# A change to a kernel

A Trainium2 kernel in raw Bass for eight cores. Each change is traced through the code before it is run; then its result is given, and at the end why.

## The inputs

From the reference program:

~~~python
kernel_name = 'mk_sandwich_d1_jaxref_1024_9f6f2f'
~~~

The reference program's inputs, by name, type and shape, before any split over the cores:

~~~text
L0_attn_x: float32 [8, 2048, 1024]
L0_attn_ln1_w: float32 [1024]
L0_attn_ln1_b: float32 [1024]
L0_attn_Wqk: float32 [256, 1024]
L0_attn_bqk: float32 [256]
L0_attn_Wv: float32 [2048, 1024]
L0_attn_bv: float32 [2048]
L0_attn_Wg: float32 [2048, 1024]
L0_attn_bg: float32 [2048]
L0_attn_Wo: float32 [1024, 2048]
L0_attn_bo: float32 [1024]
L0_attn_ln2_w: float32 [1024]
L0_attn_ln2_b: float32 [1024]
L0_attn_gamma: float32 [4, 256]
L0_attn_beta: float32 [4, 256]
L0_attn_pos_emb: float32 [65]
L0_ffn_W_fc: float32 [4096, 1024]
L0_ffn_b_fc: float32 [4096]
L0_ffn_A_fc: float32 [16, 1024]
L0_ffn_B_fc: float32 [4096, 16]
L0_ffn_W_proj: float32 [1024, 4096]
L0_ffn_b_proj: float32 [1024]
L0_ffn_A_proj: float32 [16, 4096]
L0_ffn_B_proj: float32 [1024, 16]
~~~

## The kernel

This version passes the check below. Parts that the changes do not touch are left out, as marked.

~~~python
import math
import numpy as np
import concourse.bass as bass
import concourse.mybir as mybir
from concourse.bass_utils import run_bass_kernel_spmd
F32 = mybir.dt.float32
BF16 = mybir.dt.bfloat16
AX = mybir.AxisListType.X
AF = mybir.ActivationFunctionType
OP = mybir.AluOpType
NCORES = 8
T = 2048
D = 1024
DQK = 256
E = 2048
FF = 4096
G = 64
NT = T // 128
ND = D // 128
NF = FF // 128
EPS = 1e-5
PI = math.pi
INV2PI = 1.0 / (2.0 * PI)
PI_LO = float(np.nextafter(np.float32(np.pi), np.float32(0.0)))
LORA_SCALING = 2.0
MAGIC = float(1.5 * 2 ** 23)
PORD = list(range(16, 20)) + list(range(24, 32)) + list(range(16)) + \
    list(range(20, 24))
HEAD_ORDER = (3, 0, 2, 1)
def proj_after(o1):
    return o1 >= 4 and o1 % 3 != 0
NP1 = sum(proj_after(o) for o in range(NF))
GATE_ORDER = [(g, k, e)
              for g, k in ((0, 0), (0, 1), (1, 0), (0, 2), (1, 1), (0, 3),
                           (1, 2), (1, 3), (2, 0), (2, 1), (2, 2), (2, 3),
                           (3, 0), (3, 1), (3, 2), (3, 3))
              for e in range(4)]
GATE_AT = {it: n for n, it in enumerate(GATE_ORDER)}
GATE_FILL = ((32, 34, 46), (46, 48, 59), (59, 61, 62), (62, 64, 64))
def gates_beside(k):
    if k == 0:
        return []
    return [(0, k - 1, e) for e in range(4)] + \
        ([(1, k - 2, e) for e in range(4)] if k > 1 else [])
def y_count(k, c):
    return c // 2 + 1 if k == 0 else 8 * k - 4 + c + 1
LN_STEPS = NT + 3
def ln_slots(i):
    return (0 if i < NT else 1 if i < NT + 2 else 2), min(max(i, 1), 3)
class Count:
    def __init__(self):
        self.n = 0
    def up(self):
        self.n += 1
        return 1
def build_nc():
    nc = bass.Bass("TRN2", target_bir_lowering=False)
    dr = lambda name, shape, dt, kind: nc.dram_tensor(name, shape, dt, kind=kind).ap()
    x_h = dr("x", [T, D], F32, "ExternalInput")
    wqk_h = dr("wqk", [128, 8 * DQK], F32, "ExternalInput")
    wv_h = dr("wv", [4, 128, 8 * 512], F32, "ExternalInput")
    wg_h = dr("wg", [4, 128, 8 * 512], F32, "ExternalInput")
# ... lines 63 to 76 left out
    scr_q = nc.dram_tensor("scr_q", [2, 128], F32, kind="Internal").ap()
    x2_scr = nc.dram_tensor("scr_x2", [T, D], BF16, kind="Internal").ap()
    KB = 1024
    RU = 16512
    RW = RU + 64 * KB
    RY = RW + 64 * KB
    RX = RY + 32 * KB
    RS = RX + 16 * KB
    RC = RS + 16 * KB
    def at(name, cols, dt, offset):
        return nc.alloc_sbuf_tensor_at(name, [128, cols], dt, offset=offset)
    U = at("U", 32768, BF16, RU)
    H = at("H", 32768, BF16, RU)
    TAB = at("TAB", 32768, BF16, RU)
    ZX = at("ZX", 32768, BF16, RU)
    ANG = at("ANG", 16384, F32, RU)
    TABv = TAB[:, :].rearrange("p (k s c) -> p k s c", k=4, s=16)
    ANGv = ANG[:, :].rearrange("p (k s c) -> p k s c", k=4, s=8)
    TURN = ANGv[:, :, 2, :]
    RND = ANGv[:, :, 3, :]
    M1 = TABv[:, 0:2, 15, :]
    M2 = TABv[:, 2:4, 15, :]
    def u_at(k, ei):
        return U[:, (k * 16 + ei) * 512:(k * 16 + ei + 1) * 512]
    def zx_at(t):
        i = t % 8
        o = ((i // 2) * 16 + 11 + 2 * (i % 2)) * 512
        return ZX[:, o:o + 1024]
    V = at("V", 8192, BF16, RW)
    WA = at("WA", 4096, BF16, RW + 16 * KB)
    WC = at("WC", 4096, BF16, RW + 24 * KB)
    LKT = at("LKT", 4096, BF16, RW + 32 * KB)
    WB = at("WB", 4096, BF16, RW + 40 * KB)
    LQ = at("LQ", 4096, BF16, RW + 48 * KB)
    ATT = at("ATT", 2048, BF16, RW + 56 * KB)
    LINKV = at("LINKV", 1024, BF16, RW + 60 * KB)
    WQK = at("WQK", 2048, BF16, RW + 60 * KB)
    XB = at("XB", 3 * 1024, BF16, RW)
    ZT = [at("ZT%d" % i, 1024, BF16, RW + o * KB)
          for i, o in enumerate((6, 8, 56))]
    OL = at("OL", 1024, BF16, RW + 10 * KB)
    Z2 = at("Z2", 2 * 1024, BF16, RW + 12 * KB)
    WF = WB
    WOL = at("WOL", 4096, BF16, RW + 32 * KB)
    WPJ = at("WPJ", 32 * 1024, BF16, RW)
    WPX = at("WPX", 4 * 1024, BF16, RX)
    WOX = at("WOX", 8 * 1024, BF16, RX)
    def wpj_at(f):
        if 20 <= f < 24:
            return WPX[:, (f - 20) * 1024:(f - 19) * 1024]
        return WPJ[:, f * 1024:(f + 1) * 1024]
    def wo_at(ei):
        if ei < 8:
            return WOX[:, ei * 1024:(ei + 1) * 1024]
        w = WC if ei < 12 else WOL
        return w[:, (ei % 4) * 1024:(ei % 4 + 1) * 1024]
    Y = at("Y", 16384, BF16, RY)
    OUT = at("OUT", 2 * 1024, F32, RY)
    X2T = at("X2T", 2 * 1024, BF16, RY + 8 * KB)
    def y_at(h, c, lo, n):
        o = (h * 8 + c) * 1024 + lo
        return Y[:, o:o + n]
    QK = at("QK", 2 * 1024, BF16, RX)
    UB = at("UB", 2 * 1024, BF16, RX + 4 * KB)
    LKF = at("LKF", 1024, BF16, RX + 8 * KB)
    QQ = at("QQ", 1024, BF16, RX + 10 * KB)
    QKK = at("QKK", 1024, BF16, RX + 12 * KB)
    SQ = at("SQ", 256, F32, RX + 14 * KB)
    BPJ = at("BPJ", 1024, BF16, RX + 8 * KB)
    APJ = at("APJ", 1024, BF16, RX + 10 * KB)
    BPJF = at("BPJF", 1024, F32, RX + 12 * KB)
    STG = at("STG", 4 * 1024, F32, RS)
    def stg_at(n):
        return STG[:, (n % 4) * 1024:(n % 4 + 1) * 1024]
    pos = [RC]
    def const(name, cols, dt):
        size = cols * (4 if dt == F32 else 2)
        t = at(name, cols, dt, pos[0])
        pos[0] += (size + 31) // 32 * 32
        return t
# ... lines 157 to 159 left out
    BRW = const("BRW", 1024, BF16)
    BV = at("BV", E, BF16, pos[0])
    BFCT = const("BFCT", 2048, BF16)
    AFC = const("AFC", 256, BF16)
    IDON = const("IDON", 256, BF16)
    IDENT = IDON[:, 0:128]
    ONES = IDON[:, 128:256]
    COLS = const("COLS", 146, F32)
    LN1W = COLS[:, 0:8]
    LN1B = COLS[:, 8:16]
    GAMT = COLS[:, 16:24]
    BETT = COLS[:, 24:32]
    BQK = COLS[:, 32:34]
    BGC = COLS[:, 34:50]
    BFCC = COLS[:, 50:82]
    BIAS64 = COLS[:, 82:146]
    PIDX = const("PIDX", 1, F32)
    FREQ = const("FREQ", 1, F32)
    HPI = const("HPI", 1, F32)
    EPSC = const("EPSC", 1, F32)
    E16 = const("E16", 1, F32)
    NE16 = const("NE16", 1, F32)
    PSC = const("PSC", 1, F32)
    ST6 = const("ST6", 4 * 12, F32)
    MV = const("MV", 2 * 8, F32)
    VR = const("VR", 2 * 4, F32)
    RV = const("RV", 2 * 4, F32)
    LA = const("LA", 2 * 4, F32)
    LB = const("LB", 2 * 4, F32)
    NM = const("NM", 2 * 4, F32)
    NHALF = const("NHALF", 4, F32)
    MXP = const("MXP", 64, F32)
    MXC = const("MXC", 2, F32)
    QS = const("QS", 8, F32)
    QS2 = const("QS2", 8, F32)
    FSC = at("FSC", 2 * 128, F32, RC + 4 * KB)
    T2P = at("T2P", 1024, BF16, RC)
    PP = [nc.alloc_psum_tensor("PP%d" % i, [128, 1024], F32) for i in range(4)]
    def ffn1_ps(h, o1):
        return PP[(o1 + 1) % 3 if h == 0 else o1 % 3]
    def bank(b):
        return PP[b // 2][:, (b % 2) * 512:(b % 2 + 1) * 512]
    sm = nc.alloc_semaphore
    ld_s = sm("ld_consts")
    brw_s = sm("ld_v_bias")
# ... lines 205 to 208 left out
    stg_s = [sm("staged%d" % i) for i in range(4)]
    wqk_s = sm("ld_wqk")
    wv_s = [sm("ld_wv%d" % i) for i in range(4)]
    wg_s = [sm("ld_wg%d" % i) for i in range(4)]
# ... lines 213 to 222 left out
    turn_s = sm("turns")
    rs_s = sm("rsqrt_done")
    ms_s = sm("memsets")
    yTmm_s = sm("yT_mm")
# ... lines 227 to 243 left out
    yev_s = sm("yT_out")
    tab_s = sm("sincos")
    qkev_s = sm("qk_out")
    vev_s = sm("v_out")
    gev_s = sm("gate_out")
# ... lines 249 to 259 left out
    ang_s = sm("angles")
    cosa_s = sm("cos_angles")
    xvar_s = sm("x_var")
    yd_s = sm("yT_out_vec")
# ... lines 264 to 266 left out
    lkev_s = sm("lkT_out")
    att_s = sm("att_done")
# ... lines 269 to 276 left out
    with nc.Block() as block:
        @block.sync
        def _(sp):
            for n in range(NT):
                if n >= 4:
                    sp.wait_ge(zdone_s, n - 3)
                sp.dma_start(out=stg_at(n), in_=x_h[n * 128:(n + 1) * 128, :]
                             ).then_inc(stg_s[n % 4], 16)
            for i in range(64):
                if i < 4:
# ... lines 287 to 290 left out
                sp.dma_start(out=stg_at(i), in_=src
                             ).then_inc(stg_s[i % 4], 16)
            def spread_max(r):
                sp.wait_ge(mxs_s, r + 1)
                sp.dma_start(out=scr_q[r:r + 1, :].rearrange("o p -> p o"),
                             in_=MXC[:, r:r + 1]).then_inc(qsc_s[r], 16)
                sp.wait_ge(qsc_s[r], 16)
                sp.dma_start(out=FSC[:, r * 128:(r + 1) * 128],
                             in_=scr_q[r:r + 1, :].broadcast_to([128, 128])
                             ).then_inc(qsc_s[r], 16)
            spread_max(0)
            for o1 in range(4):
                sp.wait_ge(mx_s, 61 + o1)
                sp.dma_start(out=stg_at(o1), in_=wfc_h[o1]
                             ).then_inc(stg_s[o1 % 4], 16)
            spread_max(1)
            order = [("f", o1) for o1 in range(4)]
# ... lines 308 to 313 left out
            for n in range(4, len(order)):
# ... lines 315 to 325 left out
                kind, i = order[n - 4]
                sp.wait_ge(q1_s if kind == "f" else q2_s, i + 1)
                kind, i = order[n]
                src = wfc_h[i % NF] if kind == "f" else wpj_h[PORD[i]]
                sp.dma_start(out=stg_at(n), in_=src
                             ).then_inc(stg_s[n % 4], 16)
            for nh in range(2):
                cols = slice(nh * 512, (nh + 1) * 512)
# ... lines 334 to 340 left out
        def _(g):
            def rstd(n, lo, hi):
                g.wait_ge(xvar_s, n + 1)
                g.tensor_tensor(out=RV[:, lo:hi], in0=VR[:, lo:hi],
                                in1=NHALF[:, 0:hi - lo], op=OP.pow
                                ).then_inc(rs_s, 1)
            g.iota(PIDX[:, :], [[1, 1]], channel_multiplier=1,
                   allow_small_or_imprecise_dtypes=True).then_inc(idx_s, 1)
            g.iota(RND, [[512, 4], [1, 512]], channel_multiplier=0,
                   allow_small_or_imprecise_dtypes=True).then_inc(idx_s, 1)
            g.memset(HPI[:, :], PI_LO / 2).then_inc(ms_s, 1)
            g.memset(EPSC[:, :], EPS).then_inc(ms_s, 1)
            g.memset(NHALF[:, :], -0.5).then_inc(ms_s, 1)
            for r in range(4):
                g.dma_start(out=BV[32 * r:32 * r + 1, :], in_=bv_h
                            ).then_inc(brw_s, 16)
            g.wait_ge(ang_s, 2)
            g.tensor_tensor(out=TURN, in0=TURN, in1=RND, op=OP.subtract
                            ).then_inc(turn_s, 1)
            g.wait_ge(ms_s, 3)
            rstd(0, 0, 2)
            g.wait_ge(stg_s[2], 16)
            g.dma_start(out=WQK[:, :], in_=wqk_h).then_inc(wqk_s, 16)
            g.dma_start(out=WA[:, :], in_=wv_h[0]).then_inc(wv_s[0], 16)
            rstd(1, 2, 4)
            g.memset(ATT[:, :], 0.0).then_inc(ms_s, 1)
            g.wait_ge(stg_s[2], 32)
            g.dma_start(out=WB[:, :], in_=wg_h[0]).then_inc(wg_s[0], 16)
            rstd(2, 4, 8)
            rstd(3, 0, 4)
            g.dma_start(out=WC[:, :], in_=wg_h[1]).then_inc(wg_s[1], 16)
            rstd(4, 4, 8)
            g.dma_start(out=LN2W[:, :], in_=ln2w_h).then_inc(ln2_s, 16)
            g.dma_start(out=LN2B[:, :], in_=ln2b_h).then_inc(ln2_s, 16)
            g.dma_start(out=AFC[:, :], in_=afc_h).then_inc(lor_s, 16)
            g.wait_ge(vmm_s, 16)
            g.dma_start(out=WA[:, :], in_=wv_h[1]).then_inc(wv_s[1], 16)
            g.wait_ge(gmm_s, GATE_AT[0, 3, 3] + 1)
            g.dma_start(out=WB[:, :], in_=wg_h[2]).then_inc(wg_s[2], 16)
            g.wait_ge(gmm_s, 32)
            g.dma_start(out=WC[:, :], in_=wv_h[2]).then_inc(wv_s[2], 16)
            g.wait_ge(vmm_s, 32)
            g.dma_start(out=WA[:, :], in_=wg_h[3]).then_inc(wg_s[3], 16)
            for r in range(2):
                g.dma_start(out=BRW[32 * r:32 * r + 1, :], in_=bo_h
                            ).then_inc(bo_s, 16)
            g.wait_ge(att_s, 4)
            g.wait_ge(rope_s, 16)
            g.wait_ge(gmm_s, 40)
            g.dma_start(out=WOX[:, 0:4096], in_=wo_h[0]).then_inc(wo_s, 16)
            g.wait_ge(gmm_s, 48)
            g.dma_start(out=WB[:, :], in_=wv_h[3]).then_inc(wv_s[3], 16)
            g.wait_ge(pamm_s, 24)
            g.dma_start(out=WOX[:, 4096:8192], in_=wo_h[1]).then_inc(wo_s, 16)
# ... lines 395 to 418 left out
            for i in range(3):
                g.wait_ge(st_s[i], 16 * len(range(i, NT, 3)))
            g.wait_ge(fmm_s, NF)
            for t in range(NT + 1):
# ... lines 423 to 435 left out
        def _(pe):
            def lk_transpose(r):
                pe.wait_ge(rope_s, 4 * r + 1)
                for c2 in range(2):
                    if r < 3:
                        pe.wait_ge(yev_s, y_count(r + 1, 6 + c2))
                    elif c2 == 0:
                        pe.wait_ge(att_s, r)
                    else:
                        pe.wait_ge(lkev_s, 2 * r)
                    for tt in range(4):
                        m = pe.matmul(bank(6 + c2)[:, tt * 128:(tt + 1) * 128],
                                      LKF[:, c2 * 512 + tt * 128:
                                          c2 * 512 + (tt + 1) * 128],
                                      IDENT, start=True, stop=True)
                    m.then_inc(lktmm_s, 1)
            def scores(r):
                pe.wait_ge(rope_s, 4 * r + 3)
                pe.wait_ge(lkev_s, 2 * r + 1)
                for p in range(4):
                    for c2 in range(2):
                        m = pe.matmul(bank(6)[:, p * 128:(p + 1) * 128],
                                      QKK[:, c2 * 512 + p * 128:
                                          c2 * 512 + (p + 1) * 128],
                                      QQ[:, c2 * 512 + p * 128:
                                         c2 * 512 + (p + 1) * 128],
                                      start=c2 == 0, stop=c2 == 1)
                m.then_inc(scmm_s, 1)
            def v_pair(gr, k, pr):
                w = (WA, WA, WC, WB)[gr]
                if pr == 0:
                    if k == 0:
                        pe.wait_ge(wv_s[gr], 16)
                        if gr:
                            pe.wait_ge(lkvev_s, 2 * gr)
                    if gr or k:
                        pe.wait_ge(vev_s, 16 * gr + 4 * k)
                    for tt in range(4):
                        rw = 32 * tt
                        pe.matmul(bank(tt), ONES[rw:rw + 1, :],
                                  BV[rw:rw + 1, gr * 512:(gr + 1) * 512],
                                  start=True, stop=False)
                for tt in (2 * pr, 2 * pr + 1):
                    for c in range(ND):
                        m = pe.matmul(
                            bank(tt),
                            y_at(k // 2, c, (k % 2) * 512 + tt * 128, 128),
                            w[:, c * 512:(c + 1) * 512],
                            start=False, stop=c == ND - 1)
                    m.then_inc(vmm_s, 1)
            def gate_item(gr, k, e):
                w = (WB, WC, WB, WA)[gr]
                if k == 0 and e == 0:
                    pe.wait_ge(wg_s[gr], 16)
                ng = GATE_AT[gr, k, e]
                if ng in (0, 1, 4, 5, 12, 13):
                    pe.wait_ge(qkev_s, {0: 4, 4: 6, 12: 8}[ng - e] - 1 + e)
                else:
                    pe.wait_ge(gev_s, ng - 1)
                for c in range(ND):
                    m = pe.matmul(
                        bank(4 + ng % 2),
                        w[:, c * 512 + e * 128:c * 512 + (e + 1) * 128],
                        y_at(k // 2, c, (k % 2) * 512, 512),
                        start=c == 0, stop=c == ND - 1)
                m.then_inc(gmm_s, 1)
            def gate_chunk(gr, k):
                for e in range(4):
                    gate_item(gr, k, e)
            def linkv(gr):
                pe.wait_ge(vev_s, 16 * (gr + 1))
                if gr == 0:
                    pe.wait_ge(lkev_s, 8)
                for m2 in range(2):
                    for t in range(NT):
                        m = pe.matmul(bank(m2),
                                      LKT[:, t * DQK + m2 * 128:
                                          t * DQK + (m2 + 1) * 128],
                                      V[:, t * 512:(t + 1) * 512],
                                      start=t == 0, stop=t == NT - 1)
                    m.then_inc(lkvmm_s, 1)
            def attend(gr, k, e0):
                for e in (e0, e0 + 1):
                    n = 16 * gr + 4 * k + e
                    ps = bank(6 + n % 2)
                    if n == 0:
                        pe.wait_ge(att_s, 4)
                        pe.wait_ge(rope_s, 16)
                    elif n >= 2:
# ... lines 525 to 541 left out
            def wo_tile(t):
                if t % 4 == 0:
                    pe.wait_ge(gt_s, 48 + 4 * (t // 4 + 1))
                if t == 2:
                    pe.wait_ge(gev_s, 64)
                elif t >= 3:
                    pe.wait_ge(zev_s, t - 2)
# ... lines 549 to 564 left out
            def y_transpose0():
                for tt in range(4):
                    pe.wait_ge(zdone_s, tt + 1)
                    for c in range(ND):
                        m = pe.matmul(bank(c)[:, tt * 128:(tt + 1) * 128],
                                      zx_at(tt)[:, c * 128:(c + 1) * 128],
                                      IDENT, start=True, stop=True)
                        if tt == 3:
                            m.then_inc(yTmm_s, 1)
            def y_transpose(k, c):
                b = 4 + c % 4 if k == 1 else 6 + c % 2
                if c == 0:
                    pe.wait_ge(zdone_s, 4 * k + 4)
                if k == 1:
                    if c < 2:
                        pe.wait_ge(qkev_s, c + 1)
                    elif c >= 4:
                        pe.wait_ge(yev_s, y_count(1, c - 4))
                elif c >= 2:
                    pe.wait_ge(yev_s, y_count(k, c - 2))
                elif c == 0:
                    pe.wait_ge(att_s, k - 1)
                else:
                    pe.wait_ge(lkev_s, 2 * k - 2)
                for tt in range(4):
                    m = pe.matmul(
                        bank(b)[:, tt * 128:(tt + 1) * 128],
                        zx_at(4 * k + tt)[:, c * 128:(c + 1) * 128],
                        IDENT, start=True, stop=True)
                m.then_inc(yTmm_s, 1)
            def qk_chunk(k):
                pe.wait_ge(yev_s, y_count(k, 7))
                if k == 0:
                    pe.wait_ge(yd_s, 4)
                    pe.wait_ge(wqk_s, 16)
                for qc in range(2):
                    if k >= 2:
                        pe.wait_ge(gev_s, (3, 11)[k - 2] + qc)
                    for c in range(ND):
                        m = pe.matmul(bank(4 + qc),
                                      WQK[:, c * 256 + qc * 128:
                                          c * 256 + (qc + 1) * 128],
                                      y_at(k // 2, c, (k % 2) * 512, 512),
                                      start=c == 0, stop=c == ND - 1)
                    m.then_inc(qkmm_s, 1)
            pe.wait_ge(ld_s, 32)
            y_transpose0()
            for k in range(4):
                if k:
                    lk_transpose(k - 1)
                qk_chunk(k)
                if k:
                    scores(k - 1)
                else:
                    pe.wait_ge(brw_s, 64)
                v_pair(0, k, 0)
                v_pair(0, k, 1)
                items = gates_beside(k)
                for n, it in enumerate(items):
                    gate_item(*it)
                    if k < 3:
                        for c in range(n * 8 // len(items),
                                       (n + 1) * 8 // len(items)):
                            y_transpose(k + 1, c)
                if k == 0:
                    for c in range(ND):
                        y_transpose(1, c)
            lk_transpose(3)
            gate_chunk(0, 3)
            scores(3)
            gate_chunk(1, 2)
            gate_chunk(1, 3)
            for gr in range(4):
                g0, g1, g2 = GATE_FILL[gr]
                linkv(gr)
# ... lines 640 to 667 left out
            def lora1(h):
                for nh in range(2):
                    for c in range(ND):
                        for j in range(4):
                            m = pe.matmul(
                                PP[3][32 * j:32 * j + 32,
                                      nh * 512:(nh + 1) * 512],
                                AFC[:, c * 32:(c + 1) * 32],
                                y_at(h, c, nh * 512, 512),
                                start=c == 0, stop=c == ND - 1)
                m.then_inc(t1mm_s, 1)
# ... lines 679 to 725 left out
            def ffn2_step(ps, i, f, first):
                for nh in range(2):
                    pe.matmul(ps[:, nh * 512:(nh + 1) * 512],
                              H[:, f * 1024 + i * 128:
                                f * 1024 + (i + 1) * 128],
                              wpj_at(f)[:, nh * 512:(nh + 1) * 512],
                              start=first, stop=False)
            def ffn2_halves(ps, i):
                for nh in range(2):
                    cols = slice(nh * 512, (nh + 1) * 512)
                    for f in range(NF):
                        pe.matmul(ps[:, cols],
                                  H[:, f * 1024 + i * 128:
                                    f * 1024 + (i + 1) * 128],
                                  wpj_at(f)[:, cols], start=f == 0,
                                  stop=False)
                    m = pe.matmul(ps[:, cols], T2P[:, i * 128:(i + 1) * 128],
                                  BPJ[:, cols], start=False, stop=True)
                    m.then_inc(f2mm_s if nh else f2h_s, 1)
            def ffn2_end(ps, i):
                for nh in range(2):
                    m = pe.matmul(ps[:, nh * 512:(nh + 1) * 512],
                                  T2P[:, i * 128:(i + 1) * 128],
                                  BPJ[:, nh * 512:(nh + 1) * 512],
                                  start=False, stop=True)
                m.then_inc(f2mm_s, 1)
# ... lines 752 to 803 left out
        def _(a):
# ... lines 805 to 812 left out
            a.wait_ge(ld_s, 32)
            def head(r, j):
                hidx = HEAD_ORDER[j]
                n = 4 * r + j
                if n >= 2:
                    a.wait_ge(rope_s, n - 1)
                if j == 0:
                    a.wait_ge(qkev_s, 2 * r + 2)
                for c2 in range(2):
                    q = (r % 2) * 1024 + c2 * 512
                    o = (n % 2) * 1024 + c2 * 512
                    a.activation(out=UB[:, o:o + 512], in_=QK[:, q:q + 512],
                                 func=ident,
                                 bias=BETT[:, 4 * c2 + hidx:4 * c2 + hidx + 1],
                                 scale=GAMT[:, 4 * c2 + hidx:
                                            4 * c2 + hidx + 1]
                                 ).then_inc(ub_s, 1)
            def v_out(gr, k):
                for tt in range(4):
                    n = 16 * gr + 4 * k + tt
                    a.wait_ge(vmm_s, n + 1)
                    t = 4 * k + tt
                    a.activation(out=V[:, t * 512:(t + 1) * 512],
                                 in_=bank(tt), func=AF.Silu
                                 ).then_inc(vev_s, 1)
            def gate_out(gr, k, e):
                n = GATE_AT[gr, k, e]
                a.wait_ge(gmm_s, n + 1)
                ei = 4 * gr + e
                a.activation(out=u_at(k, ei), in_=bank(4 + n % 2),
                             func=AF.Silu, bias=BGC[:, ei:ei + 1]
                             ).then_inc(gev_s, 1)
            def y_out(k, c):
                a.wait_ge(yTmm_s, 8 * k + c + 1)
                b = c if k == 0 else 4 + c % 4 if k == 1 else 6 + c % 2
                a.activation(out=y_at(k // 2, c, (k % 2) * 512, 512),
                             in_=bank(b), func=ident,
                             bias=LN1B[:, c:c + 1], scale=LN1W[:, c:c + 1]
                             ).then_inc(yev_s, 1)
            def qk_out(k):
                for qc in range(2):
                    a.wait_ge(qkmm_s, 2 * k + qc + 1)
                    q = (k % 2) * 1024 + qc * 512
                    a.activation(out=QK[:, q:q + 512], in_=bank(4 + qc),
                                 func=AF.Silu, bias=BQK[:, qc:qc + 1]
                                 ).then_inc(qkev_s, 1)
            a.wait_ge(turn_s, 1)
            a.activation(out=TABv[:, :, 9, :], in_=TURN, func=AF.Sin,
                         scale=2 * PI_LO).then_inc(tab_s, 1)
            for c in range(0, ND, 2):
                y_out(0, c)
            a.wait_ge(ms_s, 1)
            a.wait_ge(cosa_s, 1)
            for sl in (8, 10):
                a.activation(out=TABv[:, :, sl, :], in_=RND, func=AF.Sin,
                             bias=HPI[:, :], scale=-2 * PI_LO
                             ).then_inc(tab_s, 1)
            for k in range(4):
                qk_out(k)
                head(k, 0)
                head(k, 1)
                v_out(0, k)
                if k == 0:
                    head(0, 2)
                    for c in range(ND):
                        y_out(1, c)
                    head(0, 3)
                items = gates_beside(k)
                for n, it in enumerate(items):
                    gate_out(*it)
                    if n in (1, 3):
                        head(k, 2 + n // 2)
                    if k < 3:
                        for c in range(n * 8 // len(items),
                                       (n + 1) * 8 // len(items)):
                            y_out(k + 1, c)
            for n in range(20, 32):
                gate_out(*GATE_ORDER[n])
            for gr in range(4):
                for m2 in range(2):
                    a.wait_ge(lkvmm_s, 2 * gr + m2 + 1)
                    a.activation(out=LINKV[:, m2 * 512:(m2 + 1) * 512],
# ... lines 895 to 941 left out
            def h_out(h, o1):
                n = h * NF + o1
                a.wait_ge(fmm_s, n + 1)
                ps = ffn1_ps(h, o1)
                a.activation(out=H[:, o1 * 1024:(o1 + 1) * 1024],
                             in_=ps[:, :], func=AF.Gelu,
                             bias=BFCC[:, o1:o1 + 1], scale=QS[:, 3:4]
                             ).then_inc(hev_s, 1)
            def lora1_out(h):
                a.wait_ge(t1mm_s, h + 1)
                a.activation(out=T1[:, :], in_=PP[3][:, :], func=ident,
                             scale=QS[:, 5:6]).then_inc(t1ev_s, 1)
            def lora2_out(h):
                a.wait_ge(t2mm_s, h + 1)
                a.activation(out=T2P[:, :], in_=PP[3][:, :], func=ident,
                             bias=E16[:, :], scale=QS2[:, 5:6]
                             ).then_inc(t2ev_s, 1)
# ... lines 959 to 1005 left out
        def _(v):
# ... lines 1007 to 1009 left out
            def stats(lo, hi, st, mv):
                v.bn_stats(out=ST6[:, st * 12:st * 12 + 6], in_=lo
                           ).then_inc(dv, k_dv.up())
                v.bn_stats(out=ST6[:, st * 12 + 6:st * 12 + 12], in_=hi
                           ).then_inc(dv, k_dv.up())
                v.wait_ge(dv, k_dv.n)
                v.bn_aggr(out=mv, in_=ST6[:, st * 12:st * 12 + 12]
                          ).then_inc(dv, k_dv.up())
            def stage_wait():
                n = staged[0]
                staged[0] += 1
                v.wait_ge(stg_s[n % 4], 16 * (n // 4 + 1))
                return stg_at(n)
            def x_stats(k, t0, t1, n, lo=0):
                par = k % 2
                mv3 = MV[:, par * 8:par * 8 + 8].rearrange(
                    "p (t s) -> p t s", s=2)
                for tt in range(t0, t1):
                    x = stage_wait()
                    stats(x[:, 0:512], x[:, 512:1024], tt, mv3[:, tt, :])
                if n is not None:
                    o = par * 4
                    v.wait_ge(dv, k_dv.n)
                    v.tensor_scalar(out=VR[:, o + lo:o + t1],
                                    in0=mv3[:, lo:t1, 1],
                                    scalar1=1.0 + EPS, scalar2=EPS * EPS,
                                    op0=OP.mult, op1=OP.add
                                    ).then_inc(xvar_s, 1)
            def x_norm(k, t0, t1, n):
                par = k % 2
                o = par * 4
                v.wait_ge(rs_s, n + 1)
                if k >= 2 and t0 == 0:
                    v.wait_ge(yTmm_s, 8 * (k - 1))
                for tt in range(t0, t1):
                    m = MV[:, par * 8 + 2 * tt:par * 8 + 2 * tt + 1]
                    v.tensor_scalar(out=zx_at(4 * k + tt),
                                    in0=stg_at(4 * k + tt), scalar1=m,
                                    scalar2=RV[:, o + tt:o + tt + 1],
                                    op0=OP.subtract, op1=OP.mult
                                    ).then_inc(zdone_s, 1)
            def y_out0(c):
                v.wait_ge(yTmm_s, c + 1)
                v.tensor_scalar(out=y_at(0, c, 0, 512), in0=bank(c),
                                scalar1=LN1W[:, c:c + 1],
                                scalar2=LN1B[:, c:c + 1],
                                op0=OP.mult, op1=OP.add).then_inc(yd_s, 1)
            def angles():
                v.wait_ge(idx_s, 2)
                v.wait_ge(freq_s, 1)
                v.tensor_scalar(out=TURN, in0=RND, scalar1=FREQ[:, 0:1],
                                scalar2=INV2PI, op0=OP.mult, op1=OP.mult
                                ).then_inc(ang_s, 1)
                v.wait_ge(ang_s, 1)
                v.tensor_scalar(out=RND, in0=TURN, scalar1=MAGIC,
                                scalar2=MAGIC, op0=OP.add, op1=OP.subtract
                                ).then_inc(ang_s, 1)
            def cos_angles():
                v.wait_ge(turn_s, 1)
                v.scalar_tensor_tensor(out=RND, in0=TURN, scalar=0.25,
                                       in1=TURN, op0=OP.is_ge,
                                       op1=OP.subtract).then_inc(cosa_s, 1)
            def rope(r, j, d0, d1):
                n = 4 * r + j
# ... lines 1074 to 1088 left out
            sq3 = SQ[:, :].rearrange("p (c k) -> p c k", c=4)
            def rotate(r, j):
                if r == 0 and j == 0:
                    v.wait_ge(tab_s, 3)
                if j == 0:
                    if r:
                        v.wait_ge(lktmm_s, 2 * r)
                    rope(r, 0, LKF[:, 0:512], LKF[:, 512:1024])
                elif j == 1:
                    if r:
                        v.wait_ge(scmm_s, r)
                    rope(r, 1, QQ[:, 0:512], QQ[:, 512:1024])
                elif j == 2:
                    rope(r, 2, QKK[:, 0:512], QKK[:, 512:1024])
                else:
                    rope(r, 3, LQ[:, r * 512:(r + 1) * 512],
                         LQ[:, T + r * 512:T + (r + 1) * 512])
            def lk_out(r):
                for c2 in range(2):
                    v.wait_ge(lktmm_s, 2 * r + c2 + 1)
                    v.tensor_copy(
                        out=LKT3[:, 4 * r:4 * r + 4, c2 * 128:(c2 + 1) * 128],
                        in_=bank(6 + c2).rearrange("p (t k) -> p t k", t=4)
                    ).then_inc(lkev_s, 1)
            def attention(r):
                v.wait_ge(scmm_s, r + 1)
                at3 = ATT[:, r * 512:(r + 1) * 512].rearrange(
                    "p (c k) -> p c k", c=4)
                for hf in range(2):
                    q = slice(64 * hf, 64 * hf + 64)
                    b3 = COLS[q, 82:146].unsqueeze(1).broadcast_to([64, 4, 64])
                    v.scalar_tensor_tensor(
                        out=sq3[q, :, :], in0=pc3[q, :, 64 * hf:64 * hf + 64],
                        scalar=1.0 / G, in1=b3, op0=OP.mult, op1=OP.add
                    ).then_inc(dv, k_dv.up())
                v.wait_ge(dv, k_dv.n)
                v.scalar_tensor_tensor(
                    out=at3[0:64, :, 0:64], in0=sq3[0:64, :, :], scalar=0.0,
                    in1=sq3[0:64, :, :], op0=OP.max, op1=OP.mult
                ).then_inc(dv, k_dv.up())
                v.scalar_tensor_tensor(
                    out=at3[64:128, :, 64:128], in0=sq3[64:128, :, :],
                    scalar=0.0, in1=sq3[64:128, :, :], op0=OP.max,
                    op1=OP.mult).then_inc(att_s, 1)
            def maxes(n):
                for _ in range(n):
                    i = n_max[0]
                    n_max[0] += 1
                    w = stage_wait()
                    v.tensor_reduce(out=MXP[:, i:i + 1], in_=w, axis=AX,
                                    op=OP.max, apply_absolute_value=True
                                    ).then_inc(mx_s, 1)
                    if i % 32 == 31:
                        r = i // 32
                        v.wait_ge(mx_s, i + 1)
                        v.tensor_reduce(out=MXC[:, r:r + 1],
                                        in_=MXP[:, 32 * r:32 * r + 32],
                                        axis=AX, op=OP.max
                                        ).then_inc(mxs_s, 1)
            def gated(gr, k, e0):
                for e in (e0, e0 + 1):
                    n = 16 * gr + 4 * k + e
                    u = u_at(k, 4 * gr + e)
                    v.wait_ge(pamm_s, n + 1)
                    v.wait_ge(gev_s, GATE_AT[gr, k, e] + 1)
                    v.tensor_tensor(out=u, in0=bank(6 + n % 2), in1=u,
                                    op=OP.mult).then_inc(gt_s, 1)
# ... lines 1156 to 1178 left out
            def quantise(qsl, dst, done_s):
                w = stage_wait()
                v.tensor_scalar(out=w, in0=w, scalar1=qsl[:, 2:3],
                                scalar2=MAGIC, op0=OP.mult, op1=OP.add
                                ).then_inc(dv, k_dv.up())
                v.wait_ge(dv, k_dv.n)
                v.tensor_single_scalar(out=dst, in_=w, scalar=MAGIC,
                                       op=OP.subtract).then_inc(done_s, 1)
            def quant_fc(n):
                if n >= 4:
                    v.wait_ge(fmain_s, n - 3)
                quantise(QS, WF[:, (n % 4) * 1024:(n % 4 + 1) * 1024], q1_s)
            def quant_pj(i):
                if i == 0:
                    v.wait_ge(womm_s, NT)
                if i == 8:
                    v.wait_ge(olnev_s, NT)
                if i == 12:
                    v.wait_ge(womm_s, NT)
                    v.wait_ge(y2t_s, 16 * NT)
                    for b in range(3):
                        v.wait_ge(st_s[b], 16 * len(range(b, NT, 3)))
                quantise(QS2, wpj_at(PORD[i]), q2_s)
            def ln_small(o, lo, hi, mv3):
                v.wait_ge(dv, k_dv.n)
                v.tensor_scalar(out=VR[:, o + lo:o + hi],
                                in0=mv3[:, lo:hi, 1], scalar1=1.0, scalar2=EPS,
                                op0=OP.mult, op1=OP.add
                                ).then_inc(dv, k_dv.up())
                v.tensor_single_scalar(out=NM[:, o + lo:o + hi],
                                       in_=mv3[:, lo:hi, 0], scalar=-1.0,
                                       op=OP.mult).then_inc(dv, k_dv.up())
                v.wait_ge(dv, k_dv.n)
                v.reciprocal(out=RV[:, o + lo:o + hi], in_=VR[:, o + lo:o + hi]
                             ).then_inc(lnv_s, 1)
# ... lines 1214 to 1271 left out
            def final_add(t):
                v.wait_ge(x2l_s[t % 2], 16 * (t // 2 + 1))
                for j, (lo, n) in enumerate(
                        ((0, 1024),) if t < NT - 1 else
                        ((0, 512), (512, 512))):
                    at_o = (t % 2) * 1024 + lo
                    v.wait_ge(ofin_s, t + 1 + j)
                    v.tensor_add(out=OUT[:, at_o:at_o + n],
                                 in0=OUT[:, at_o:at_o + n],
                                 in1=X2T[:, at_o:at_o + n]
                                 ).then_inc(out_s, 1)
# ... lines 1283 to 1287 left out
            x_norm(0, 2, 4, 1)
            v.wait_ge(ld_s, 32)
            for c in range(1, ND, 2):
                y_out0(c)
            cos_angles()
            v.tensor_single_scalar(out=E16[:, :], in_=PIDX[:, :], scalar=16.0,
                                   op=OP.is_equal).then_inc(dv, k_dv.up())
            v.wait_ge(dv, k_dv.n)
            v.tensor_scalar(out=NE16[:, :], in0=E16[:, :], scalar1=-1.0,
                            scalar2=1.0, op0=OP.mult, op1=OP.add
                            ).then_inc(dv, k_dv.up())
            v.wait_ge(ms_s, 4)
            x_stats(1, 0, 2, None)
            rotate(0, 0)
            x_stats(1, 2, 4, 2)
            rotate(0, 1)
            x_norm(1, 0, 4, 2)
            rotate(0, 2)
            rotate(0, 3)
            for k in range(1, 4):
                lk_out(k - 1)
                if k < 3:
                    x_stats(k + 1, 0, 4, k + 2)
                attention(k - 1)
                if k < 3:
                    x_norm(k + 1, 0, 4, k + 2)
                for j in range(4):
                    rotate(k, j)
                    if k == 3:
                        maxes(2)
            lk_out(3)
            attention(3)
            maxes(6)
# ... lines 1321 to 1379 left out
    def by_group(w):
        wt = np.asarray(w).T.reshape(8, 128, 4, 512)
        return ct(wt.transpose(2, 1, 0, 3).reshape(4, 128, 4096))
# ... lines 1383 to 1430 left out
def kernel(**inputs):
    in_maps = _prep_inputs(inputs)
    nc = build_nc()
    res = run_bass_kernel_spmd(nc, in_maps, core_ids=list(range(NCORES)))
    out = np.stack([np.asarray(r["out"]) for r in res.results], axis=0)
    return out.astype(np.float32)
~~~

## The check

Each version is built for the chip and then run in the instruction-level simulator with its race detector on. The run must end, and the outputs must be finite and agree with the reference within bounds. A version can fail by a data race, a semaphore race, a deadlock, NaN or inf, wrong values, a read of memory that it has not written, or a refusal by the build. The simulator fills memory that was never written with NaN and refuses most reads of bytes that still belong to an earlier tile.

## Change 1, to the kernel above

~~~diff
--- before.py
+++ after.py
@@ -31,19 +31,16 @@
     return o1 >= 4 and o1 % 3 != 0
 NP1 = sum(proj_after(o) for o in range(NF))
 GATE_ORDER = [(g, k, e)
-              for g, k in ((0, 0), (0, 1), (1, 0), (0, 2), (1, 1), (0, 3),
+              for g, k in ((0, 0), (0, 1), (1, 0), (1, 1), (0, 2), (0, 3),
                            (1, 2), (1, 3), (2, 0), (2, 1), (2, 2), (2, 3),
                            (3, 0), (3, 1), (3, 2), (3, 3))
               for e in range(4)]
 GATE_AT = {it: n for n, it in enumerate(GATE_ORDER)}
 GATE_FILL = ((32, 34, 46), (46, 48, 59), (59, 61, 62), (62, 64, 64))
 def gates_beside(k):
-    if k == 0:
-        return []
-    return [(0, k - 1, e) for e in range(4)] + \
-        ([(1, k - 2, e) for e in range(4)] if k > 1 else [])
+    return GATE_ORDER[8 * (k - 1):8 * k] if k else []
 def y_count(k, c):
-    return c // 2 + 1 if k == 0 else 8 * k - 4 + c + 1
+    return 4 * k + c // 2 + 1 if k < 2 else 8 * k - 8 + c + 1
 LN_STEPS = NT + 3
 def ln_slots(i):
     return (0 if i < NT else 1 if i < NT + 2 else 2), min(max(i, 1), 3)
@@ -351,25 +348,27 @@
             g.memset(HPI[:, :], PI_LO / 2).then_inc(ms_s, 1)
             g.memset(EPSC[:, :], EPS).then_inc(ms_s, 1)
             g.memset(NHALF[:, :], -0.5).then_inc(ms_s, 1)
+            g.wait_ge(ang_s, 2)
+            g.tensor_tensor(out=TURN[:, 3:4, :], in0=TURN[:, 3:4, :],
+                            in1=RND[:, 3:4, :], op=OP.subtract
+                            ).then_inc(turn_s, 1)
+            g.dma_start(out=WQK[:, :], in_=wqk_h).then_inc(wqk_s, 16)
+            g.dma_start(out=WA[:, :], in_=wv_h[0]).then_inc(wv_s[0], 16)
+            g.wait_ge(ms_s, 3)
+            rstd(0, 0, 2)
             for r in range(4):
                 g.dma_start(out=BV[32 * r:32 * r + 1, :], in_=bv_h
                             ).then_inc(brw_s, 16)
-            g.wait_ge(ang_s, 2)
-            g.tensor_tensor(out=TURN, in0=TURN, in1=RND, op=OP.subtract
-                            ).then_inc(turn_s, 1)
-            g.wait_ge(ms_s, 3)
-            rstd(0, 0, 2)
-            g.wait_ge(stg_s[2], 16)
-            g.dma_start(out=WQK[:, :], in_=wqk_h).then_inc(wqk_s, 16)
-            g.dma_start(out=WA[:, :], in_=wv_h[0]).then_inc(wv_s[0], 16)
             rstd(1, 2, 4)
+            g.wait_ge(stg_s[1], 32)
+            g.dma_start(out=WB[:, :], in_=wg_h[0]).then_inc(wg_s[0], 16)
+            rstd(2, 4, 6)
+            rstd(3, 6, 8)
             g.memset(ATT[:, :], 0.0).then_inc(ms_s, 1)
-            g.wait_ge(stg_s[2], 32)
-            g.dma_start(out=WB[:, :], in_=wg_h[0]).then_inc(wg_s[0], 16)
-            rstd(2, 4, 8)
-            rstd(3, 0, 4)
+            g.wait_ge(stg_s[3], 32)
             g.dma_start(out=WC[:, :], in_=wg_h[1]).then_inc(wg_s[1], 16)
-            rstd(4, 4, 8)
+            rstd(4, 0, 4)
+            rstd(5, 4, 8)
             g.dma_start(out=LN2W[:, :], in_=ln2w_h).then_inc(ln2_s, 16)
             g.dma_start(out=LN2B[:, :], in_=ln2b_h).then_inc(ln2_s, 16)
             g.dma_start(out=AFC[:, :], in_=afc_h).then_inc(lor_s, 16)
@@ -437,8 +436,8 @@
             def lk_transpose(r):
                 pe.wait_ge(rope_s, 4 * r + 1)
                 for c2 in range(2):
-                    if r < 3:
-                        pe.wait_ge(yev_s, y_count(r + 1, 6 + c2))
+                    if r < 2:
+                        pe.wait_ge(yev_s, y_count(r + 2, 6 + c2))
                     elif c2 == 0:
                         pe.wait_ge(att_s, r)
                     else:
@@ -488,8 +487,8 @@
                 if k == 0 and e == 0:
                     pe.wait_ge(wg_s[gr], 16)
                 ng = GATE_AT[gr, k, e]
-                if ng in (0, 1, 4, 5, 12, 13):
-                    pe.wait_ge(qkev_s, {0: 4, 4: 6, 12: 8}[ng - e] - 1 + e)
+                if ng in (0, 1, 8, 9, 16, 17):
+                    pe.wait_ge(qkev_s, {0: 4, 8: 6, 16: 8}[ng - e] - 1 + e)
                 else:
                     pe.wait_ge(gev_s, ng - 1)
                 for c in range(ND):
@@ -499,9 +498,6 @@
                         y_at(k // 2, c, (k % 2) * 512, 512),
                         start=c == 0, stop=c == ND - 1)
                 m.then_inc(gmm_s, 1)
-            def gate_chunk(gr, k):
-                for e in range(4):
-                    gate_item(gr, k, e)
             def linkv(gr):
                 pe.wait_ge(vev_s, 16 * (gr + 1))
                 if gr == 0:
@@ -578,14 +574,20 @@
                 if k == 1:
                     if c < 2:
                         pe.wait_ge(qkev_s, c + 1)
+                    elif c >= 4 and c % 2:
+                        pe.wait_ge(yd_s, 4 + (c - 4) // 2 + 1)
                     elif c >= 4:
                         pe.wait_ge(yev_s, y_count(1, c - 4))
                 elif c >= 2:
                     pe.wait_ge(yev_s, y_count(k, c - 2))
+                elif k == 2 and c == 0:
+                    pe.wait_ge(yev_s, y_count(1, 6))
+                elif k == 2:
+                    pe.wait_ge(yd_s, 8)
                 elif c == 0:
-                    pe.wait_ge(att_s, k - 1)
+                    pe.wait_ge(att_s, 1)
                 else:
-                    pe.wait_ge(lkev_s, 2 * k - 2)
+                    pe.wait_ge(lkev_s, 2)
                 for tt in range(4):
                     m = pe.matmul(
                         bank(b)[:, tt * 128:(tt + 1) * 128],
@@ -594,12 +596,13 @@
                 m.then_inc(yTmm_s, 1)
             def qk_chunk(k):
                 pe.wait_ge(yev_s, y_count(k, 7))
+                if k < 2:
+                    pe.wait_ge(yd_s, 4 * k + 4)
                 if k == 0:
-                    pe.wait_ge(yd_s, 4)
                     pe.wait_ge(wqk_s, 16)
                 for qc in range(2):
                     if k >= 2:
-                        pe.wait_ge(gev_s, (3, 11)[k - 2] + qc)
+                        pe.wait_ge(gev_s, 8 * (k - 1) - 1 + qc)
                     for c in range(ND):
                         m = pe.matmul(bank(4 + qc),
                                       WQK[:, c * 256 + qc * 128:
@@ -609,31 +612,35 @@
                     m.then_inc(qkmm_s, 1)
             pe.wait_ge(ld_s, 32)
             y_transpose0()
-            for k in range(4):
-                if k:
-                    lk_transpose(k - 1)
+            qk_chunk(0)
+            pe.wait_ge(brw_s, 64)
+            v_pair(0, 0, 0)
+            v_pair(0, 0, 1)
+            for c in range(ND):
+                y_transpose(1, c)
+            for k in range(1, 4):
+                if k > 1:
+                    lk_transpose(k - 2)
                 qk_chunk(k)
-                if k:
-                    scores(k - 1)
-                else:
-                    pe.wait_ge(brw_s, 64)
+                if k > 1:
+                    scores(k - 2)
                 v_pair(0, k, 0)
                 v_pair(0, k, 1)
-                items = gates_beside(k)
-                for n, it in enumerate(items):
+                for n, it in enumerate(gates_beside(k)):
                     gate_item(*it)
-                    if k < 3:
-                        for c in range(n * 8 // len(items),
-                                       (n + 1) * 8 // len(items)):
-                            y_transpose(k + 1, c)
-                if k == 0:
-                    for c in range(ND):
-                        y_transpose(1, c)
+                    if k < 3 and n >= 4:
+                        y_transpose(k + 1, 2 * n - 8)
+                        y_transpose(k + 1, 2 * n - 7)
+            lk_transpose(2)
+            gate_item(*GATE_ORDER[24])
+            scores(2)
+            gate_item(*GATE_ORDER[25])
             lk_transpose(3)
-            gate_chunk(0, 3)
+            for n in range(26, 29):
+                gate_item(*GATE_ORDER[n])
             scores(3)
-            gate_chunk(1, 2)
-            gate_chunk(1, 3)
+            for n in range(29, 32):
+                gate_item(*GATE_ORDER[n])
             for gr in range(4):
                 g0, g1, g2 = GATE_FILL[gr]
                 linkv(gr)
@@ -856,6 +863,7 @@
                     a.activation(out=QK[:, q:q + 512], in_=bank(4 + qc),
                                  func=AF.Silu, bias=BQK[:, qc:qc + 1]
                                  ).then_inc(qkev_s, 1)
+            a.wait_ge(ang_s, 3)
             a.wait_ge(turn_s, 1)
             a.activation(out=TABv[:, :, 9, :], in_=TURN, func=AF.Sin,
                          scale=2 * PI_LO).then_inc(tab_s, 1)
@@ -867,27 +875,31 @@
                 a.activation(out=TABv[:, :, sl, :], in_=RND, func=AF.Sin,
                              bias=HPI[:, :], scale=-2 * PI_LO
                              ).then_inc(tab_s, 1)
-            for k in range(4):
+            qk_out(0)
+            head(0, 0)
+            head(0, 1)
+            v_out(0, 0)
+            for c in range(0, ND, 2):
+                y_out(1, c)
+            for k in range(1, 4):
                 qk_out(k)
-                head(k, 0)
-                head(k, 1)
+                if k == 1:
+                    head(0, 2)
+                    head(0, 3)
                 v_out(0, k)
-                if k == 0:
-                    head(0, 2)
-                    for c in range(ND):
-                        y_out(1, c)
-                    head(0, 3)
-                items = gates_beside(k)
-                for n, it in enumerate(items):
+                for n, it in enumerate(gates_beside(k)):
                     gate_out(*it)
-                    if n in (1, 3):
-                        head(k, 2 + n // 2)
-                    if k < 3:
-                        for c in range(n * 8 // len(items),
-                                       (n + 1) * 8 // len(items)):
-                            y_out(k + 1, c)
-            for n in range(20, 32):
+                    if k > 1 and n in (1, 3):
+                        head(k - 1, 2 + n // 2)
+                    if k < 3 and n >= 4:
+                        y_out(k + 1, 2 * n - 8)
+                        y_out(k + 1, 2 * n - 7)
+                    if n in (6, 7):
+                        head(k, n - 6)
+            for n in range(24, 32):
                 gate_out(*GATE_ORDER[n])
+                if n in (25, 27):
+                    head(3, 2 + (n - 25) // 2)
             for gr in range(4):
                 for m2 in range(2):
                     a.wait_ge(lkvmm_s, 2 * gr + m2 + 1)
@@ -1048,9 +1060,10 @@
                                     scalar2=RV[:, o + tt:o + tt + 1],
                                     op0=OP.subtract, op1=OP.mult
                                     ).then_inc(zdone_s, 1)
-            def y_out0(c):
-                v.wait_ge(yTmm_s, c + 1)
-                v.tensor_scalar(out=y_at(0, c, 0, 512), in0=bank(c),
+            def y_out_vec(k, c):
+                v.wait_ge(yTmm_s, 8 * k + c + 1)
+                v.tensor_scalar(out=y_at(0, c, k * 512, 512),
+                                in0=bank(4 + c % 4 if k else c),
                                 scalar1=LN1W[:, c:c + 1],
                                 scalar2=LN1B[:, c:c + 1],
                                 op0=OP.mult, op1=OP.add).then_inc(yd_s, 1)
@@ -1064,7 +1077,12 @@
                 v.tensor_scalar(out=RND, in0=TURN, scalar1=MAGIC,
                                 scalar2=MAGIC, op0=OP.add, op1=OP.subtract
                                 ).then_inc(ang_s, 1)
+                v.wait_ge(ang_s, 2)
+                v.tensor_tensor(out=TURN[:, 0:3, :], in0=TURN[:, 0:3, :],
+                                in1=RND[:, 0:3, :], op=OP.subtract
+                                ).then_inc(ang_s, 1)
             def cos_angles():
+                v.wait_ge(ang_s, 3)
                 v.wait_ge(turn_s, 1)
                 v.scalar_tensor_tensor(out=RND, in0=TURN, scalar=0.25,
                                        in1=TURN, op0=OP.is_ge,
@@ -1288,7 +1306,7 @@
             x_norm(0, 2, 4, 1)
             v.wait_ge(ld_s, 32)
             for c in range(1, ND, 2):
-                y_out0(c)
+                y_out_vec(0, c)
             cos_angles()
             v.tensor_single_scalar(out=E16[:, :], in_=PIDX[:, :], scalar=16.0,
                                    op=OP.is_equal).then_inc(dv, k_dv.up())
@@ -1296,25 +1314,38 @@
             v.tensor_scalar(out=NE16[:, :], in0=E16[:, :], scalar1=-1.0,
                             scalar2=1.0, op0=OP.mult, op1=OP.add
                             ).then_inc(dv, k_dv.up())
+            x_stats(1, 0, 2, 2)
+            x_norm(1, 0, 2, 2)
+            x_stats(1, 2, 4, 3, 2)
+            x_norm(1, 2, 4, 3)
+            for c in range(1, ND, 2):
+                y_out_vec(1, c)
+            rotate(0, 0)
+            rotate(0, 1)
+            x_stats(2, 0, 4, 4)
+            rotate(0, 2)
+            x_norm(2, 0, 4, 4)
+            rotate(0, 3)
+            x_stats(3, 0, 4, 5)
+            x_norm(3, 0, 4, 5)
             v.wait_ge(ms_s, 4)
-            x_stats(1, 0, 2, None)
-            rotate(0, 0)
-            x_stats(1, 2, 4, 2)
-            rotate(0, 1)
-            x_norm(1, 0, 4, 2)
-            rotate(0, 2)
-            rotate(0, 3)
-            for k in range(1, 4):
-                lk_out(k - 1)
-                if k < 3:
-                    x_stats(k + 1, 0, 4, k + 2)
-                attention(k - 1)
-                if k < 3:
-                    x_norm(k + 1, 0, 4, k + 2)
-                for j in range(4):
-                    rotate(k, j)
-                    if k == 3:
-                        maxes(2)
+            lk_out(0)
+            rotate(1, 0)
+            attention(0)
+            for j in range(1, 4):
+                rotate(1, j)
+            lk_out(1)
+            rotate(2, 0)
+            attention(1)
+            maxes(2)
+            for j in range(1, 4):
+                rotate(2, j)
+                maxes(2)
+            lk_out(2)
+            rotate(3, 0)
+            attention(2)
+            for j in range(1, 4):
+                rotate(3, j)
             lk_out(3)
             attention(3)
             maxes(6)
~~~

### Trace

1. The diff, hunk by hunk.
   - `GATE_ORDER` swaps (0,2) and (1,1). `gates_beside(k)` becomes a slice of 8, and `y_count` has new arithmetic.
   - gpsimd: the turn subtract shrinks to `TURN[:, 3:4, :]`. The WQK, WA, BV, WB and WC loads and the ATT memset move. There are six `rstd` calls on `xvar_s`/`rs_s`.
   - PE: new waits for banks 4 to 7 (`yev_s`, `yd_s`, `att_s`, `lkev_s`, `qkev_s`, `gev_s`), and a reordered main sequence. `gate_chunk` is removed.
   - ACT: waits `ang_s` 3. Odd columns of chunk 1 leave its stream, and heads are re-placed.
   - DVE: `y_out_vec`, a third angles instruction and a new order of stats, norm, rotate, lk_out, attention and maxes.

2. Are the counters consistent? ACT runs `y_out` for four even c of k=0, four even c of k=1, then eight each for k=2 and 3.
   - `y_count(0,7)`=4, `y_count(1,0)`=5, `y_count(1,6)`=8, `y_count(2,0)`=9, `y_count(2,7)`=16, `y_count(3,7)`=24.
   - DVE gives `yd_s` 1..4 for k=0 and 5..8 for k=1. All agree.

3. Angles. DVE increments `ang_s` three times. After `wait_ge(ang_s, 2)` DVE updates TURN blocks 0 to 2 and gpsimd updates block 3, which are disjoint.
   - Could `cos_angles` overwrite RND while gpsimd reads block 3? It waits `turn_s` 1 and `ang_s` 3.
   - ACT's Sin over all of TURN waits both too. Each half has its own signal.

4. Statistics. xvar indices 0 and 1 belong to chunk 0; the calls for them are partly in unprinted lines, not guessed at.
   - `x_stats(1,0,2,2)` writes VR[4:6] and pairs with `rstd(2, 4, 6)`, which waits xvar 3. `x_stats(1,2,4,3,2)` writes VR[6:8] and pairs with `rstd(3, 6, 8)`, waiting 4.
   - Chunk 2 pairs with `rstd(4, 0, 4)` and chunk 3 with `rstd(5, 4, 8)`.
   - Is VR[4:8] rewritten while gpsimd reads it? `x_norm(1,2,4,3)` waited `rs_s` 4 first. RV[4:8] is rewritten only after xvar 6, which DVE issues after chunk 1's norms and further dv waits.

5. Loads. WQK and WA no longer wait for `stg_s[2]`. Does anything live there? The printed buffers at RW+60 KiB and RW+16 KiB (LINKV, the later weights) are filled much later, so the old wait was only pacing.
   - `wait_ge(stg_s[1], 32)` needs tiles 1 and 5. Tile 5 is issued after zdone 2, so tile 1 has landed; tile 9 cannot be issued before zdone 6, after tile 5 is read. The two increments are ordered.
   - `stg_s[3]` at 32 has the same form with tiles 3, 7 and 11 (zdone 8). Neither wait needs an rstd placed after it.
   - The Trainium skill's DMA page warns that two transfers in flight on one semaphore can mix their counts. Here no two on one stage slot are in flight.

6. ATT memset. `ms_s` reaches 4 after `rstd(3)`. DVE waits `ms_s` 4 before `attention(0)`, and PE reads ATT only behind `att_s` 4.

7. PSUM, chunk 1. `qk_chunk(0)` waits yev 4 and yd 4, so all eight banks of chunk 0 are drained.
   - `y_transpose(1,0)` and (1,1) take banks 4 and 5 after qkev 1 and 2. c=4 waits yev 5, c=5 waits yd 5, c=6 waits yev 6, c=7 waits yd 6. These are exactly the readers of c=0, 1, 2, 3.
   - `qk_chunk(1)` waits yev 8 and yd 8. ACT reads banks 4 and 6, DVE 5 and 7, so the bank-per-quadrant collision rule of the Trainium skill's PSUM page is met.

8. PSUM, chunks 2 and 3. `y_transpose(2,0)` bank 6 waits yev 8, and (2,1) bank 7 waits yd 8.
   - `lk_transpose(0)` waits yev 15 and 16. `scores(0)` on bank 6 waits lkev 1.
   - `y_transpose(3,0)` waits att 1, (3,1) lkev 2. `lk_transpose(1)` waits yev 23 and 24.
   - `lk_transpose(2)` waits att 2 and lkev 4; (3) waits att 3 and lkev 6. Each names the last reader of its bank.

9. Banks 4 and 5. Gates 0 and 1 wait qkev 3 and 4; 8 and 9 wait 5 and 6; 16 and 17 wait 7 and 8. `qk_chunk(2)` waits gev 7 and 8, and `qk_chunk(3)` gev 15 and 16. Gate 24 waits gev 23, the reader of gate 22. No overlap remains.

10. SBUF reuse. `x_norm(2)` reuses ZX tiles 0..3 after yTmm 8; `x_norm(3)`, now early, waits yTmm 16, so tiles 4..7 are free.
    - Gates of groups 0 and 1 fill slots 0 to 7; ZX uses 11 to 14, tables 8 to 10, M1/M2 15. TURN and RND (4 to 7) are last read before `tab_s` 3, which `rotate(0,0)` waits for, and ACT waits rope 1 in `head(0,2)` before the group 1 gates.
    - QK parity 0 is rewritten by `qk_out(2)` after `head(1,1)` has waited rope 4, which covers `head(0,3)`; parity 1 by `qk_out(3)` after `head(2,1)` has waited rope 8, which covers `head(1,3)` at k=2, n=3.
    - LKF: `rotate(2,0)` waits lktmm 4. QQ and QKK follow scmm.
    - WB reloads after `GATE_AT[0,3,3]+1` = 24, the last group 0 gate; WC after 32.

11. Is there a cycle? First trip: PE transposes chunk 1 after v_pair(0,0). ACT evacuates after `v_out(0,0)` and DVE before any rotate, so `qk_chunk(1)` proceeds. `head(0,2)` needs rope 1, already reachable. zdone 12 needs `rotate(0,2)`, which needs `head(0,2)`, which ACT runs before `v_out(0,1)`.

12. Middle trip: `lk_out(0)` needs `lk_transpose(0)`, which needs yev 16, emitted before `head(1,1)`. `rotate(1,0)` needs `head(1,0)` (rope 3). `head(1,2)` needs rope 5 and `head(1,3)` rope 6, both ahead of `lk_out(1)`. `y_transpose(3,0)` needs att 1 and zdone 16, both before that too. Then `scores(1)` needs lkev 3 and rope 7, available.

13. Last trip: `scores(2)` needs lkev 5 and rope 11; `rotate(2,2)` uses `head(2,2)` at k=3, n=1. `lk_transpose(3)` needs rope 13 and att 3. `head(3,2)` sits after gate 25, which PE issues before that transpose. `head(3,3)` sits after gate 27, which precedes `scores(3)` (rope 15). No cycle forms.

14. Maxes: 2+3·2+6 = 14, as before (4·2+6). They start after `x_norm(3)`, so stage order holds. Rope's body is partly left out; its calls keep their order. Whether an unprinted line calls `gate_chunk` cannot be checked.

15. Forecast. No fault was found. The riskiest new access is PE writing bank 5 or 7 after DVE has read an odd column of chunk 1; `pe.wait_ge(yd_s, 4 + (c - 4) // 2 + 1)`, `pe.wait_ge(yd_s, 4 * k + 4)` and `pe.wait_ge(yd_s, 8)` close it. A pass is expected.

Verdict before the run: it passes the check (chance of passing: 88 in 100).

### Result

The version passed the check. It also gave the right result on a Trainium2 chip.

## Why change 1 passed

A near version failed with a data race:

~~~text
RaceCondition: Single-core race (core 0)
WRITE(UB_71) without proper synchronization with prior op READ(UB_71) which is DVE instruction #156, but this WRITE is only synchronized with DVE instructions through #150.
Prior Instruction I-7157 : DVE TensorTensor out=[dt.bfloat16@TAB_45_set+24064:[[32768, 128], [8192, 2], [1, 512]]] in=[dt.bfloat16@UB_71_set:[[2048, 128], [1, 1024]], dt.bfloat16@TAB_45_set+29184:[[32768, 128], [1, 1024]]] op=AluOpType.mult  update:S[dve_step]++1
[cut]
~~~

From that version to this one:

~~~diff
--- before.py
+++ after.py
@@ -499,7 +499,4 @@
                         start=c == 0, stop=c == ND - 1)
                 m.then_inc(gmm_s, 1)
-            def gate_chunk(gr, k):
-                for e in range(4):
-                    gate_item(gr, k, e)
             def linkv(gr):
                 pe.wait_ge(vev_s, 16 * (gr + 1))
@@ -900,12 +897,8 @@
                     if n in (6, 7):
                         head(k, n - 6)
-            gate_out(*GATE_ORDER[24])
-            head(3, 0)
-            gate_out(*GATE_ORDER[25])
-            head(3, 1)
-            for n in range(26, 32):
+            for n in range(24, 32):
                 gate_out(*GATE_ORDER[n])
-                if n in (27, 29):
-                    head(3, 2 + (n - 27) // 2)
+                if n in (25, 27):
+                    head(3, 2 + (n - 25) // 2)
             for gr in range(4):
                 for m2 in range(2):
~~~

The tightest place is `UB`, two slots chosen by `n % 2` in `head`. The only guard is `a.wait_ge(rope_s, n - 1)`, which covers `rope` of head n-2, the slot's previous reader. That is enough only if each n is written once and in order.

Here, at k=3, `if n in (6, 7)` issues n=12 and 13, and the last loop issues `head(3, 2)` after gate 25 and `head(3, 3)` after gate 27: 12, 13, 14, 15, each once.

The near version kept the k=3 calls and also ran `head(3, 0)` after gate 24 and `head(3, 1)` after gate 25. The second `head(3, 0)` waits for `rope_s` 11, and ACT had already waited for 12 at the first `head(3, 1)`. The reader of the slot is the thirteenth rope, `rotate(3, 0)`, so it is not covered. The message fits: the read starts at `UB_71` offset 0 (even slot), and its table operand at 29184 = 57·512 lies in block 3, slot 9, so r=3. The exact write is likely the duplicate `head(3, 0)`; the message does not name it.

The PSUM side holds too: odd columns of chunk 1 are released by `yd_s` 5 to 8, even ones by `yev_s` 5 to 8. The deciding rule is in the code; the race report confirms it.

The trace in hindsight. The forecast was right. Steps 7 to 9 recount correctly for the banks, and steps 11 to 13 for the absence of a cycle. The gap is UB: steps 11 to 13 quote rope counts for `head` only as liveness, and step 10 lists ZX, QK, LKF, QQ and QKK but not the two UB slots. The once-per-n order of the heads, on which this version differs from the near one, was never tested as a write-after-read. Step 4 leaned on unprinted calls for xvar 0 and 1, and step 14 left rope's body and any further `gate_chunk` call open. The pass settles that the build meets no missing `gate_chunk`, and the chip run gave the right result.

To carry over. When calls that fill a two-slot buffer move between loops, list the index n of every call in engine order: a wait computed from n protects the slot only if each n occurs once, so look for the old calls left beside the new ones.
